# A change to a kernel

A Trainium2 kernel in raw Bass. Each change is traced through the code before it is run; then its result is given, and at the end why.

## The inputs

From the reference program:

~~~python
kernel_name = 'mk_macaron_d1_jaxref_r8_05fe4f'
~~~

The reference program's inputs, by name, type and shape:

~~~text
L0_attn_x: float32 [8, 512, 128]
L0_attn_Wq: float32 [128, 128]
L0_attn_Wk: float32 [128, 64]
L0_attn_Wv: float32 [128, 64]
L0_attn_Wo: float32 [128, 128]
L0_attn_head_scales: float32 [8]
L0_attn_head_dirs: float32 [8, 3]
L0_ffn_gate_w: float32 [16, 128]
L0_ffn_w1: float32 [16, 128, 512]
L0_ffn_w2: float32 [16, 512, 128]
~~~

## The kernel

This version passes the check below. Parts that the changes do not touch are left out, as marked.

~~~python
from contextlib import ExitStack
import numpy as np
import concourse.bass as bass
from concourse import mybir
F32 = mybir.dt.float32
BF16 = mybir.dt.bfloat16
I32 = mybir.dt.int32
ALU = mybir.AluOpType
ACT = mybir.ActivationFunctionType
X = mybir.AxisListType.X
P = 128
B, T, D = 8, 512, 128
TOKENS = B * T
TILES = TOKENS // P
TB = T // P
H, KV, HD = 8, 4, 16
G = H // KV
SINKS = 4
E, FF = 16, 512
CAP = 320
PAIRS = E // 2
HALF = P // 2
PC = 2 * CAP // P
EARLY = 3
FC = FF // P
ROW = D + 4
MEAN, RSTD, WEIGHT, TOKEN = D, D + 1, D + 2, D + 3
NOWHERE = 8000.0
EPS = 1e-5
SCALE = 0.25
MASKED = -1e30
PAYS = 4
RG = P // KV
HEADS = H + KV
SINK_FROM = 2
ST = TB - SINK_FROM
def constants():
# ... lines 38 to 40 left out
    def add(name, a):
        a = np.ascontiguousarray(a, np.float32).reshape(P, -1)
        tabs[name] = a
        cols[name] = a.shape[1]
# ... lines 45 to 54 left out
    row = np.arange(P)[:, None]
    sink_of = np.where(p % RG < SINKS, p % RG, -1)
    own_kv = (row // RG == np.arange(KV)[None, :]) & (row % RG < SINKS)
    add("own_kv", np.broadcast_to(own_kv[:, :, None], (P, KV, 2 * HD)))
    add("repeat", sink_of[None, :] == row)
    add("sink_rows", np.repeat((row // RG == np.arange(KV)[None, :]) & (row % RG < HD), SINKS, 1))
    add("sink_rows1", np.repeat((row // RG == np.arange(KV)[None, :]) & (row % RG <= HD), SINKS, 1))
    tabs16, cols16 = {}, {}
    def addh(name, a):
        tabs16[name] = np.ascontiguousarray(a, np.float32).reshape(P, -1)
        cols16[name] = tabs16[name].shape[1]
    addh("identb", np.eye(P))
    prev = np.where(p[None, :] > q[:, None], 0.0, MASKED)
    own = np.where(p[None, :] <= q[:, None], 0.0, MASKED)
    addh("window", np.concatenate([prev, own], 1))
    addh("turned_window", np.concatenate([prev.T, own.T], 1))
    prev_sinks = np.where(p[None, :] < SINKS, 0.0, prev)
    addh("window1", np.concatenate([prev_sinks, own], 1))
    addh("turned_window1", np.concatenate([prev_sinks.T, own.T], 1))
    addh("rolled_window", np.roll(np.concatenate([prev.T, own.T], 1), HALF, 0))
    addh("rolled_window1", np.roll(np.concatenate([prev_sinks.T, own.T], 1), HALF, 0))
    addh("upto", p[:, None] <= p[None, :])
    addh("ones", np.ones((P, P)))
    at, ath, o = {}, {}, 0
    for k, c in cols.items():
        at[k] = (o, o + c)
        o += c
    o = 0
    for k, c in cols16.items():
        ath[k] = (o, o + c)
        o += c
    bf16 = mybir.dt.np(BF16)
    return np.concatenate(list(tabs.values()), 1), at, np.concatenate(list(tabs16.values()), 1).astype(bf16), ath
class Count:
    def __init__(self, sem):
        self.sem, self.base, self.local, self.turn = sem, 0, 0, None
    def enter(self, turn, per):
        self.base, self.local, self.turn, self.per = self.value(), 0, turn, per
    def leave(self, turns):
        assert self.local == self.per, (self.sem, self.local, self.per)
        self.base, self.local, self.turn = self.base + turns * self.per, 0, None
    def value(self):
        at = self.base + self.local
        return at if self.turn is None else self.turn * self.per + at
    def up(self):
        self.local += 1
        return self.value()
class Bank:
    def __init__(self):
        self.last = None
    def take(self, eng, i, sem, reads, wait=lambda eng, s, value: eng.wait_ge(s, value)):
        if self.last is not None:
            s, value, at = self.last
            v = value(at if isinstance(at, int) == isinstance(i, int) else i - 1)
            if not isinstance(v, int) or v > 0:
                wait(eng, s, v)
        self.last = (sem, reads, i)
    def drain(self, eng, i):
        s, value, at = self.last
        eng.wait_ge(s, value(at if isinstance(at, int) else i - 1))
def macaron(nc, x, Wq, Wk, Wv, Wo, head_scales, head_dirs, gate_w, w1, w2, out):
    cf, at, ch, ath = constants()
# ... lines 117 to 119 left out
    slots_d = [nc.dram_tensor(f"slots{i}", (E * CAP, ROW), F32, kind="Internal").ap() for i in range(2)]
    x1_d = nc.dram_tensor("x1", (TOKENS, D), F32, kind="Internal").ap()
# ... lines 122 to 129 left out
    with ctx:
        def sb(name, shape, dt=F32):
            return ctx.enter_context(nc.sbuf_tensor(name, shape, dt))
        def sem(name):
            return ctx.enter_context(nc.semaphore(name))
# ... lines 135 to 137 left out
        tab16 = {k: cht[:, a:b] for k, (a, b) in ath.items()}
# ... lines 139 to 185 left out
        amv = sb("amv", [P, TB, 2])
        aveps = sb("aveps", [P, TB])
        arstd = sb("arstd", [P, TB])
        anbias = sb("anbias", [P, TB])
        an = sb("an", [P, TB, D])
        anT = sb("anT", [P, TB, P])
        qkv = sb("qkv", [P, TB, H + KV, HD])
        vall = sb("vall", [P, TILES, KV, HD])
        vaug = sb("vaug", [P, TB, KV, 2 * HD])
        roped = sb("roped", [P, TB, HEADS, HD])
        qk = [sb(f"qk{i}", [P, TB, HEADS, RG]) for i in range(3)]
        rtmp = sb("rtmp", [P, TB, H + KV, HD])
        dprod = sb("dprod", [P, TB, H, 3])
        dsum = sb("dsum", [P, TB, H])
        dscaled = sb("dscaled", [P, TB, H])
        qkT = sb("qkT", [P, TB, 3 * P])
        qnT = [sb(f"qnT{i}", [P, G, P]) for i in range(2)]
        ksink = sb("ksink", [P, KV * SINKS])
        mx = sb("mx", [P, H])
        junk = sb("junk", [P, H, 2 * P], BF16)
        nsink = sb("nsink", [P, H])
        ksinkb = sb("ksinkb", [P, KV, RG])
        psT = [sb(f"psT{i}", [P, G * P]) for i in range(2)]
        vsink = [sb(f"vsink{i}", [P, P]) for i in range(2)]
        probs = [sb(f"probs{i}", [P, KV, G, 2, P]) for i in range(2)]
        ou = sb("ou", [P, G, P])
        rden = sb("rden", [P, G, KV])
        on = sb("on", [P, D])
        oT = sb("oT", [P, P])
        sc = [ctx.enter_context(nc.psum_tensor(f"sc{i}", [P, 2, 512], F32)) for i in range(2)]
        b4, b5, b6, b7 = (ctx.enter_context(nc.psum_tensor(f"b{i}", [P, 512], F32)) for i in (4, 5, 6, 7))
        hid = [sc[0][:, 0, 0:CAP], sc[0][:, 1, 0:CAP], sc[1][:, 0, 0:CAP], sc[1][:, 1, 0:CAP]]
        yps = [b6[:, 0:CAP], b7[:, 0:CAP]]
        b7r, b7s, b7v = b7[:, D:2 * D], b7[:, 2 * D:2 * D + H * SINKS], b7[:, 3 * D:4 * D]
# ... lines 220 to 277 left out
        qk_copied = sem("qk_copied")
# ... lines 279 to 298 left out
        N_WEIGHTS = 8
        def wait(eng, s, value):
            if not isinstance(value, int) or value > 0:
                eng.wait_ge(s, value)
        def wait_apart(eng, s, value):
            if isinstance(value, int):
                return wait(eng, s, value)
            value = eng.to_reg(value)
            eng.wait_ge(tables_in, 48)
            eng.wait_ge(s, value)
        def has(i, n):
            return not isinstance(i, int) or 0 <= i < n
        def sweep(eng, step, start, lo, hi, stop, counts=()):
            for i in range(start, lo):
                step(i)
            with eng.Fori(lo, hi) as i:
                for c, per in counts:
                    c.enter(i - lo, per)
                step(i)
            for c, per in counts:
                c.leave(hi - lo)
            for i in range(hi, stop):
                step(i)
        def sweep2(eng, step, start, lo, hi, stop, counts=()):
            for i in range(start, lo):
                step(i, i // 2, i % 2)
            with eng.Fori(lo // 2, hi // 2) as j:
                for c, per in counts:
                    c.enter(j - lo // 2, per)
                for u in range(2):
                    step(j * 2 + u, j, u)
            for c, per in counts:
                c.leave((hi - lo) // 2)
            for i in range(hi, stop):
                step(i, i // 2, i % 2)
        E_LO, E_HI = 1, PAIRS - 1
        E2_LO, E2_HI = 2, PAIRS - 2
        HALVES = (range(0, TB // 2), range(TB // 2, TB))
        LAST = 2 * B - 1
        def scattered_of(b):
            return scattered[b % PAYS], 16 * TB * ((B + b) // PAYS)
        def tiles(n, k):
            return xall[:, bass.ds(n, k), :]
        def rotate(v, link, u, bb, turn=lambda: None):
            half, h = HD // 2, HEADS
            two = slice(2 * u, 2 * u + 2)
            v.memset(qk[bb % 3][:, two, 0:H, HD:HD + 1], 0.0)
            v.tensor_tensor(roped[:, two], qkv[:, two], cos4[:, two].unsqueeze(2).to_broadcast([P, 2, h, HD]), ALU.mult)
            v.tensor_tensor(rtmp[:, two, :, 0:half], qkv[:, two, :, half:], sin4[:, two, 0:half].unsqueeze(2).to_broadcast([P, 2, h, half]), ALU.mult)
            link(v.tensor_tensor(rtmp[:, two, :, half:], qkv[:, two, :, 0:half], sin4[:, two, half:].unsqueeze(2).to_broadcast([P, 2, h, half]), ALU.mult))
            turn()
            v.tensor_tensor(qk[bb % 3][:, two, :, 0:HD], roped[:, two], rtmp[:, two], ALU.add).then_inc(a_roped, 1)
        def sink_tile(b, t):
            return b * ST + t - SINK_FROM
        block = ctx.enter_context(nc.Block())
        @block.sync
        def _(sp):
            def load(b):
                wait(sp, x_in[b % 2], 16 * (b // 2))
                sp.dma_start(xall[:, TB * b:TB * (b + 1), :], x_b[b]).then_inc(x_in[b % 2], 16)
# ... lines 359 to 378 left out
            for g in range(G):
                sp.dma_start(dirs[:, KV * g:KV * (g + 1), :],
                             head_dirs.rearrange("(j g) c -> g j c", g=G)[g].unsqueeze(0).to_broadcast([P, KV, 3])).then_inc(weights_in, 16)
            sp.dma_start(hs[:, :], head_scales.unsqueeze(0).to_broadcast([P, H])).then_inc(weights_in, 16)
            sp.dma_start(x1_d, x_rows).then_inc(x_copied, 16)
            def experts(phase):
# ... lines 385 to 428 left out
        def _(pe):
            mm, turn = nc.tensor.matmul, nc.tensor.transpose
            bank4, bank5, bank6, bank7 = Bank(), Bank(), Bank(), Bank()
            def warm(n, into=sc[1][:, 1, :]):
                for _ in range(n):
                    mm(into, identb, cht[:, 0:512], start=True, stop=True)
# ... lines 435 to 437 left out
            def beside(eng, s, value):
                pass
            def r_turn(g, i, g_of, bank, ps, normed, ts=range(TB)):
                bank.take(pe, i, r_xnT, lambda i: g_of(i) + 1)
                for t in ts:
                    pe.wait_ge(r_xn, normed + (t + 1))
                    last = turn(ps[:, P * t:P * (t + 1)], xn[:, t, :], ident)
                last.then_inc(r_turned, 1)
            def r_logit(g, i, g_of, bank, ps, ts=range(TB), free=lambda eng, s, value: eng.wait_ge(s, value)):
                pe.wait_ge(r_xnT, g + 1)
                bank.take(pe, i, r_diff, lambda i: g_of(i) + 1, free)
                for t in ts:
                    last = mm(ps[:, E * t:E * (t + 1)], xnT[:, t, :], gwT[:, :], start=(t == ts[0]), stop=(t == ts[-1]), skip_group_check=True)
                last.then_inc(r_logits, 1)
            def r_ranks(g, i, g_of, bank, ps, ts=range(TB)):
                n = len(ts)
                pe.wait_ge(r_onehot, g + 1)
                if bank is not None:
                    bank.take(pe, i, r_based, lambda i: g_of(i) + 1)
                mm(ps[:, 0:n * E], tab16["upto"], onehot[:, ts[0]:ts[0] + n].rearrange("p t e -> p (t e)"), start=True, stop=False, skip_group_check=True)
                for t in range(n):
                    last = mm(ps[:, E * (t + 1):E * (n + 1)].rearrange("p (t e) -> p t e", e=E), tab16["ones"],
                              onehot[:, ts[0] + t:ts[0] + t + 1, :].to_broadcast([P, n - t, E]), start=False, stop=(t == n - 1), skip_group_check=True)
                last.then_inc(r_rank, 1)
            def route_step(k):
                if has(k + 1, B):
                    r_turn(k + 1, k, lambda i: i + 1, bank4, b4, (k + 1) * TB)
                if has(k, B):
                    r_ranks(k, k, lambda i: i, bank7, b7r)
                if has(k + 1, B):
                    r_logit(k + 1, k, lambda i: i + 1, bank5, b5)
            for k in range(-1, B):
                route_step(k)
            def experts(phase):
                g0 = PAIRS * phase
                def turn_in(p):
                    g = p + g0
                    wait(pe, e_rows, (max(g - 2, g0) if isinstance(p, int) else g - 2) * PC)
                    n = EARLY if isinstance(p, int) and p == 0 else 4
                    for c in range(PC):
                        pe.wait_ge(e_xn, g * PC + (c + 1))
                        last = turn(b4[:, P * c:P * (c + 1)] if c < n else b5[:, P * (c - n):P * (c - n + 1)], en[:, c, :], ident)
                        if n == EARLY and c == n - 1:
                            last.then_inc(e_early, 1)
                    last.then_inc(e_turned, 1)
                def up(p, a):
                    g = p + g0
                    pe.wait_ge(w1_in[a], (g + 1) * 16)
                    if a == 0:
                        pe.wait_ge(e_xT, g + 1)
                        if isinstance(p, int) and p == 0:
                            pe.wait_ge(e_early_xT, phase + 1)
                    for f in range(FC):
                        wait(pe, e_gelu, (g * 2 + a - 1) * FC + f + 1)
                        mm(hid[f], w1s[a][:, P * f:P * (f + 1)], enT[:, :, HALF * a:HALF * (a + 1)],
                           start=True, stop=True).then_inc(e_hid, 1)
                def down(p, a):
                    g = p + g0
                    pe.wait_ge(w2_in[a], (g + 1) * 16)
                    wait(pe, e_yT[a], g)
                    for f in range(FC):
                        pe.wait_ge(e_gelu, (g * 2 + a) * FC + f + 1)
                        last = mm(yps[a], w2s[a][:, f, :], hT[a][:, f, :], start=(f == 0), stop=(f == FC - 1))
                    last.then_inc(e_yps[a], 1)
                def turn_back(p):
                    g = p + g0
                    for a in range(2):
                        pe.wait_ge(e_yT[a], g + 1)
                    if has(p + 2, PAIRS):
                        pe.wait_ge(e_xT, g + 3)
                    else:
                        pe.wait_ge(e_rows, g * PC)
                    for c in range(PC):
                        last = turn(b4[:, P * c:P * (c + 1)] if c < 4 else b5[:, 0:P], yT[:, c, :], ident)
                    last.then_inc(e_back, 1)
                def step(p):
# ... lines 514 to 525 left out
                    if has(p, PAIRS):
                        down(p, 0)
                    if has(p - 1, PAIRS) and not (isinstance(p, int) and p == PAIRS - 1):
                        turn_back(p - 1)
                pe.wait_ge(scattered[PAYS - 1], 16 * TB * (B // PAYS) * (1 + phase))
                warm(8)
                sweep(pe, step, -1, E_LO, E_HI, PAIRS + 1)
            bank4.drain(pe, 0)
            bank5.drain(pe, 0)
            bank6.drain(pe, 0)
            bank7.drain(pe, 0)
            experts(0)
            pe.wait_ge(e_gelu, 2 * PAIRS * FC)
            pe.wait_ge(e_rows, PAIRS * PC)
            for a in range(2):
                pe.wait_ge(e_yT[a], PAIRS)
            pe.wait_ge(weights_in, 16 * N_WEIGHTS)
            pe.wait_ge(weights_scaled, 1)
            warm(40)
            def a_turn(bb, b):
                bank6.take(pe, b, a_xnT, lambda b: b + 4)
                for t in range(TB):
                    pe.wait_ge(a_xn, bb * TB + (t + 1))
                    last = turn(b6[:, P * t:P * (t + 1)], an[:, t, :], ident)
                last.then_inc(a_turned, 1)
            def a_project(bb, b, half):
                pe.wait_ge(a_xnT, bb + 1)
                bank6.take(pe, b, a_qkv_copied, lambda b: (b + 2) * 2 + half + 1)
                for u in range(2):
                    last = mm(b6[:, 2 * D * u:2 * D * (u + 1)], anT[:, 2 * half + u, :], wqkv[:, :],
                              start=(u == 0), stop=(u == 1), skip_group_check=True)
                last.then_inc(a_qkv, 1)
            def turn_qk(n, t, bb, b, d):
                pe.wait_ge(a_bent, bb * 2 + t // 2 + 1)
                bank4.take(pe, b, qk_copied, lambda b: b * TB + d + 1)
                for i in range(3):
                    last = turn(b4[:, P * i:P * (i + 1)], qk[bb % 3][:, t, KV * i:KV * (i + 1), :].rearrange("p h c -> p (h c)"), ident)
                last.then_inc(qk_turned, 1)
            def turn_qn(n, t, b):
                pe.wait_ge(nm_ready, n + 1)
                bank6.take(pe, b, qn_copied, lambda b: b * TB + t + 1)
                for g in range(G):
                    last = turn(b6[:, P * g:P * (g + 1)], qk[b % 3][:, t, KV * g:KV * (g + 1), :].rearrange("p h c -> p (h c)"), ident)
                last.then_inc(qn_turned, 1)
            def masks(n, t, h, maxed):
                wait(pe, s_maxed, maxed)
                for jj in range(2):
                    bank = sc[h][:, jj, :].rearrange("p (g k) -> p g k", g=G)
                    table = tab16[("rolled_window" if jj else "turned_window") + ("1" if t == 1 else "")]
                    for c in range(KV):
                        lo, hi = RG * c if t else P, P + RG * (c + 1)
                        at = (RG * c + HALF * jj) % P
                        mm(bank[RG * c:RG * (c + 1), :, lo:hi], identb[at:at + RG, at:at + RG],
                           table[at:at + RG, lo:hi].unsqueeze(1).to_broadcast([RG, G, hi - lo]),
                           start=True, stop=False, skip_group_check=True)
            def score(t, j, g):
                lo = 0 if t else P
                rows_j = slice(RG * j, RG * (j + 1))
                bank = sc[j // 2][:, j % 2, :].rearrange("p (g k) -> p g k", g=G)
                return mm(bank[:, g, lo:2 * P], qkT[rows_j, t, P * g:P * (g + 1)],
                          qkT[rows_j, t - 1:t + 1, G * P:] if t else qkT[rows_j, t, G * P:],
                          start=(g == 0), stop=(g == G - 1), skip_group_check=True)
            def turned_score(t, j, kb):
                rows_j = slice(RG * j, RG * (j + 1))
                bank = sc[j // 2][:, j % 2, :].rearrange("p (g b q) -> p g b q", b=2, g=G)
                return mm(bank[:, :, kb], qkT[rows_j, t - 1 + kb, G * P:], qnT[t % 2][rows_j], start=False, stop=(kb == 1), skip_group_check=True)
            def both_scores(c, tc, k, t, h):
                fresh_half, old_half = has(c, TILES), has(k, TILES)
                if old_half:
                    pe.wait_ge(qn_copied, k + 1)
                    masks(k, t, 1 - h, c * 2 + h if fresh_half else c * 2)
                if fresh_half:
                    pe.wait_ge(qk_copied, c + 1)
                    if c == 1:
                        pe.wait_ge(s_maxed, 1 + h)
                    wait(pe, st_exp, c * 2 - 3 + h)
                for i in range(2):
                    for jj in range(2):
                        if fresh_half:
                            last_s = score(tc, 2 * h + jj, i)
                            if i and jj:
                                last_s.then_inc(s_ready, 1)
                    for jj in range(2):
                        if old_half and (i or t):
                            last_t = turned_score(t, 2 * (1 - h) + jj, i)
                            if i and jj:
                                last_t.then_inc(st_ready, 1)
            def sink_scores(t, b, free):
                pe.wait_ge(a_ksink, b + 1)
                bank7.take(pe, b, nm_ready, lambda b: b * TB + t + 1, free)
                for g in range(G):
                    last = mm(b7s[:, KV * SINKS * g:KV * SINKS * (g + 1)], qkT[:, t, P * g:P * (g + 1)], ksink[:, :],
                              start=(g == 0), stop=(g == G - 1), skip_group_check=True)
                last.then_inc(sink_ready, 1)
            def turned_sinks(k, t, b):
                pe.wait_ge(qn_copied, k + 1)
                bank4.take(pe, b, ps_exp, lambda b: sink_tile(b, t) + 1)
                mm(b4[:, 0:G * P], ksinkb[:, :, :].rearrange("p j s -> p (j s)"), qnT[t % 2][:].rearrange("p g q -> p (g q)"), start=True, stop=True).then_inc(ps_ready, 1)
            def sink_values(b, free):
                bank7.take(pe, b, a_vsink, lambda b: b + 1, free)
                pe.wait_ge(v_copied, b * TB + 1)
                mm(b7v, tab["repeat"][0:SINKS, :],
                   vaug[0:SINKS, 0].rearrange("p j c -> p (j c)"), start=True, stop=True).then_inc(a_vs, 1)
            def values(n, t):
                pe.wait_ge(v_copied, n + 1)
                wait(pe, u_copied, n)
                wait(pe, o_normed, n)
# ... lines 633 to 641 left out
            def sink_product(t, bb):
                pe.wait_ge(ps_exp, sink_tile(bb, t) + 1)
                pe.wait_ge(a_vsink, bb + 1)
                mm(b5[:, 0:G * P], vsink[bb % 2][:, :], psT[t % 2][:, :], start=False, stop=True, skip_group_check=True).then_inc(pv_ready, 1)
            def turn_sums(n):
                pe.wait_ge(u_copied, n + 1)
                for g in range(G):
                    last = turn(b5[:, P * (G + g):P * (G + g + 1)], ou[:, g, :], ident)
                last.then_inc(u_turned, 1)
            def turn_out(n, b, d, t=0):
                pe.wait_ge(o_normed, n + 1)
                if t >= SINK_FROM:
                    pe.wait_ge(o_copied, n)
                else:
                    bank4.take(pe, b, o_copied, lambda b: b * TB + d + 1)
                turn(b4[:, 3 * P:4 * P], on[:, :], ident).then_inc(o_turned, 1)
            def project(n, b, d):
                pe.wait_ge(o_copied, n + 1)
                bank7.take(pe, b, x_added, lambda b: b * TB + d + 1)
                mm(b7[:, 0:D], oT[:, :], wo[:, :], start=True, stop=True).then_inc(wo_ready, 1)
            def step(b):
                for t in range(TB):
# ... lines 664 to 759 left out
        def _(act):
            act.wait_ge(gw_turned, 1)
            nc.scalar.copy(gwT[:, :], b6[:, 0:E]).then_inc(gw_copied, 1)
            def normalise(n0, dst, r, nb, done, which=range(TB)):
                for t in which:
                    nc.scalar.activation(dst[:, t, :], tiles(n0 + t, 1).rearrange("p a d -> p (a d)"), ACT.Identity,
                                         scale=r[:, t:t + 1], bias=nb[:, t:t + 1]).then_inc(done, 1)
            def r_norm_wait(g):
                wait_apart(act, r_turned, min(g, LAST))
                wait_apart(act, r_shift, g + 1)
            def r_copy(g, ps=b4, ts=range(TB)):
                act.wait_ge(r_turned, g + 1)
                wait(act, r_logits, min(g, LAST))
                nc.scalar.copy(xnT[:, ts[0]:ts[-1] + 1].rearrange("p t c -> p (t c)"), ps[:, P * ts[0]:P * (ts[-1] + 1)]).then_inc(r_xnT, 1)
            def r_exps(g, ts=range(TB)):
                act.wait_ge(r_diff, g + 1)
                some = slice(ts[0], ts[-1] + 1)
                nc.scalar.activation(lexp[:, some].rearrange("p t e -> p (t e)"), ldiff[:, some].rearrange("p t e -> p (t e)"), ACT.Exp).then_inc(r_exp, 1)
            def r_pay(b, ts=range(TB)):
                act.wait_ge(*scattered_of(b))
                nc.scalar.copy(pay[b % PAYS][:, ts[0]:ts[-1] + 1, 0:D], tiles(b * TB + ts[0], len(ts))).then_inc(r_payx, 1)
            def route_step(k):
                if has(k + 1, B):
                    r_norm_wait(k + 1)
                    normalise((k + 1) * TB, xn, rstd[k + 1], nbias, r_xn)
                    r_copy(k + 1)
                if has(k, B):
                    r_exps(k)
                    act.wait_ge(x_in[k % 2], 16 * (k // 2 + 1))
                    wait(act, scattered[k % PAYS], 16 * TB * (k // PAYS))
                    nc.scalar.copy(pay[k % PAYS][:, :, 0:D], tiles(k * TB, TB)).then_inc(r_payx, 1)
            for k in range(-1, B):
                route_step(k)
            def experts(phase):
# ... lines 794 to 796 left out
                wait(act, e_hid, g0 * (2 * FC))
                nc.scalar.copy(enT[:, EARLY:, :].rearrange("p c q -> p (c q)"), b5[:, 0:P * (PC - EARLY)]).then_inc(e_xT, 1)
                def gelus(p, a):
                    g = p + g0
                    wait(act, e_yps[a], g)
                    for f in range(FC):
                        act.wait_ge(e_hid, (g * 2 + a) * FC + f + 1)
                        nc.scalar.activation(hT[a][:, f, :], hid[f], ACT.Gelu_apprx_tanh).then_inc(e_gelu, 1)
                def y_copy(p, a):
                    g = p + g0
                    act.wait_ge(e_yps[a], g + 1)
                    wait(act, e_back, g)
                    nc.scalar.copy(yT[:, :, HALF * a:HALF * (a + 1)], yps[a].rearrange("p (c q) -> p c q", c=PC)).then_inc(e_yT[a], 1)
                def step(p):
                    if has(p, PAIRS):
                        gelus(p, 0)
                    if has(p - 1, PAIRS):
                        y_copy(p - 1, 1)
                    if has(p, PAIRS):
                        gelus(p, 1)
                        y_copy(p, 0)
# ... lines 818 to 821 left out
            def a_norm_wait(bb):
                wait_apart(act, a_turned, bb)
                wait_apart(act, a_shift, bb + 1)
            def qkv_copy(bb, half):
                act.wait_ge(a_qkv, bb * 2 + half + 1)
                wait(act, a_roped, bb * 2)
                ps = b6[:, :].rearrange("p (u h d) -> p u h d", u=2, d=HD)
                nc.scalar.copy(qkv[:, 2 * half:2 * half + 2], ps[:, :, 0:H + KV])
                nc.scalar.copy(vall[:, bass.ds(bb * TB + 2 * half, 2)].rearrange("p u k d -> p u (k d)"),
                               b6[:, :].rearrange("p (u c) -> p u c", u=2)[:, :, D + KV * HD:]).then_inc(a_qkv_copied, 1)
            def sums_copy(f):
                act.wait_ge(pv_ready, f + 1)
                wait(act, u_turned, f)
                nc.scalar.copy(ou[:].rearrange("p g q -> p (g q)"), b5[:, 0:G * P]).then_inc(u_copied, 1)
            def out_copy(f):
                act.wait_ge(o_turned, f + 1)
                wait(act, wo_ready, f)
                nc.scalar.copy(oT[:, :], b4[:, 3 * P:4 * P]).then_inc(o_copied, 1)
            def qk_copy(d, td):
                act.wait_ge(qk_turned, d + 1)
                nc.scalar.copy(qkT[:, td, :], b4[:, 0:3 * P]).then_inc(qk_copied, 1)
            def qn_copy(k, t):
                act.wait_ge(qn_turned, k + 1)
                nc.scalar.copy(qnT[t % 2][:].rearrange("p g q -> p (g q)"), b6[:, 0:G * P]).then_inc(qn_copied, 1)
            def exps(k, t, h):
                act.wait_ge(st_ready, k * 2 + h + 1)
                wait(act, pv_ready, k - 1)
                if t:
                    nc.scalar.activation(probs[t % 2][:, 2 * h:2 * h + 2].rearrange("p j g b q -> p j (g b q)"),
                                         sc[h][:], ACT.Exp).then_inc(st_exp, 1)
                else:
                    nc.scalar.activation(probs[0][:, 2 * h:2 * h + 2, :, 1].rearrange("p j g q -> p (j g) q"),
                                         sc[h][:].rearrange("p j (g b q) -> p (j g) b q", g=G, b=2)[:, :, 1], ACT.Exp).then_inc(st_exp, 1)
            def sink_exps(k, t, b):
                act.wait_ge(ps_ready, sink_tile(b, t) + 1)
                wait(act, pv_ready, k - 1)
                nc.scalar.activation(psT[t % 2][:, :], b4[:, 0:G * P], ACT.Exp).then_inc(ps_exp, 1)
            def anT_copy(bb):
                act.wait_ge(a_turned, bb + 1)
                wait(act, a_qkv, bb * 2)
                nc.scalar.copy(anT[:].rearrange("p t c -> p (t c)"), b6[:, :]).then_inc(a_xnT, 1)
            def step(b):
                for t in range(TB):
# ... lines 865 to 943 left out
        def _(dve):
            v = nc.vector
            chain = Count(vec_chain)
            def link(ins, wait=wait):
                ins.then_inc(vec_chain, 1)
                wait(dve, vec_chain, chain.up())
            def mark(ins):
                ins.then_inc(vec_chain, 1)
                return chain.up()
            def need(value):
                wait(dve, vec_chain, value)
            def fresh_ranks():
                v.tensor_copy(base[:, :], tab["base"])
                link(v.tensor_copy(tok_now[:, :], tab["token"]))
            def bn_stats(n0, st, ts):
                for t in ts:
                    ins = v.bn_stats(st[:, t, :], tiles(n0 + t, 1).rearrange("p a d -> p (a d)"))
                mark(ins)
            def aggregate(st, m, ve, done, ts=range(TB)):
                some = slice(ts[0], ts[-1] + 1)
                need(chain.value())
                for t in ts:
                    ins = v.bn_aggr(m[:, t, :], st[:, t, :])
                link(ins)
                v.tensor_scalar(ve[:, some], m[:, some, 1], EPS, None, ALU.add).then_inc(done, 1)
            def means(n0, st, m, ve, done, ts=range(TB)):
                bn_stats(n0, st, ts)
                aggregate(st, m, ve, done, ts)
            def shift(m, r, nb, done, ts=range(TB)):
                some = slice(ts[0], ts[-1] + 1)
                v.scalar_tensor_tensor(nb[:, some], m[:, some, 0], -1.0, r[:, some], ALU.mult, ALU.mult).then_inc(done, 1)
            def r_shift_of(g, s, ts=range(TB)):
                dve.wait_ge(r_rstd, g + 1)
                wait(dve, r_xn, min(g, LAST) * TB)
                shift(mv[s], rstd[s], nbias, r_shift, ts)
            def r_route(g, s, n, before, ps, ts=range(TB)):
                n_ts, some = len(ts), slice(ts[0], ts[-1] + 1)
                logits = ps[:, ts[0] * E:(ts[-1] + 1) * E].rearrange("p (t e) -> p t e", e=E)
                dve.wait_ge(r_logits, g + 1)
                largest = mark(v.tensor_reduce(lmax[:, some], logits, X, ALU.max))
                need(largest)
                v.tensor_tensor(ldiff[:, some], logits, lmax[:, some].unsqueeze(2).to_broadcast([P, n_ts, E]), ALU.subtract).then_inc(r_diff, 1)
                dve.wait_ge(r_diff, g + 1)
                candidates = mark(v.scalar_tensor_tensor(cand[:, some], ldiff[:, some], 0.0, tab["descend"].unsqueeze(1).to_broadcast([P, n_ts, E]), ALU.is_equal, ALU.mult))
                need(candidates)
                chosen = mark(v.tensor_reduce(first[:, some], cand[:, some], X, ALU.max))
                need(chosen)
                v.tensor_tensor(onehot[:, some], cand[:, some], first[:, some].unsqueeze(2).to_broadcast([P, n_ts, E]), ALU.is_equal).then_inc(r_onehot, 1)
                wait(dve, scattered[s], before)
                v.tensor_copy(pay[s][:, some, MEAN], mv[n][:, some, 0])
                v.tensor_copy(pay[s][:, some, RSTD], rstd[n][:, some])
                v.tensor_copy(pay[s][:, some, TOKEN], tok_now[:, some])
                v.tensor_scalar(tok_now[:, some], tok_now[:, some], float(T), None, ALU.add)
            def r_places(g, ps=b7r, ts=range(TB)):
                n_ts, some = len(ts), slice(ts[0], ts[-1] + 1)
                dve.wait_ge(r_rank, g + 1)
                link(v.tensor_tensor(place[:, some], ps[:, 0:n_ts * E].rearrange("p (t e) -> p t e", e=E),
                                     base[:, :].unsqueeze(1).to_broadcast([P, n_ts, E]), ALU.add))
                v.tensor_tensor(base[:, :], ps[:, n_ts * E:(n_ts + 1) * E], base[:, :], ALU.add).then_inc(r_based, 1)
            def r_own(g, ts=range(TB)):
                some = slice(ts[0], ts[-1] + 1)
                v.tensor_tensor(place[:, some], place[:, some], onehot[:, some], ALU.mult)
                dve.wait_ge(r_exp, g + 1)
                v.tensor_reduce(lsum[:, some], lexp[:, some], X, ALU.add)
                return mark(v.tensor_scalar(limit[:, some], first[:, some], -float(CAP), float((E + 1) * CAP), ALU.mult, ALU.add))
            def r_slot(g, s, own, ts=range(TB)):
                some = slice(ts[0], ts[-1] + 1)
                need(own)
                slotted = mark(v.tensor_reduce(slot[:, some], place[:, some], X, ALU.add))
                doubled = mark(v.tensor_scalar(lsum[:, some], lsum[:, some], 2.0, None, ALU.mult))
                need(slotted)
                link(v.tensor_tensor(valid[:, some], slot[:, some], limit[:, some], ALU.is_lt))
                v.reciprocal(pay[s][:, some, WEIGHT], lsum[:, some])
                link(v.scalar_tensor_tensor(slot[:, some], slot[:, some], NOWHERE, valid[:, some], ALU.subtract, ALU.mult))
                v.tensor_scalar(slot_i[s][:, some], slot[:, some], NOWHERE, None, ALU.add).then_inc(r_slots, 1)
            def r_place(g, s, ps=b7r, ts=range(TB)):
                r_places(g, ps, ts)
                r_slot(g, s, r_own(g, ts), ts)
            def r_means(k):
                dve.wait_ge(x_in[k % 2], 16 * (k // 2 + 1))
                means(k * TB, stats, mv[k], veps[k], r_var)
# ... lines 1025 to 1043 left out
            def experts(phase):
# ... lines 1045 to 1058 left out
                def copy_in(p):
                    g = p + g0
                    if isinstance(p, int) and p == 0:
                        dve.wait_ge(e_early, phase + 1)
                        wait(dve, e_hid, g * (2 * FC))
                        v.tensor_copy(enT[:, 0:EARLY, :].rearrange("p c q -> p (c q)"), b4[:, 0:P * EARLY]).then_inc(e_early_xT, 1)
                        return
                    dve.wait_ge(e_turned, g + 1)
                    wait(dve, e_hid, g * (2 * FC))
                    v.tensor_copy(enT[:, 0:4, :].rearrange("p c q -> p (c q)"), b4[:, :])
                    v.tensor_copy(enT[:, 4, :], b5[:, 0:P]).then_inc(e_xT, 1)
                def add_back(p, u, before):
                    g = p + g0
                    wait(dve, e_scattered[u], before * (16 * PC))
                    r = rows[:, bass.ds(p, 1)].rearrange("p a c w -> p (a c) w")
                    v.tensor_copy(ytok[u][:, :], r[:, :, TOKEN])
                    dve.wait_ge(e_back, g + 1)
                    for c in range(PC):
                        v.scalar_tensor_tensor(yrow[u][:, c, :], b4[:, P * c:P * (c + 1)] if c < 4 else b5[:, 0:P],
                                               r[:, c, WEIGHT:WEIGHT + 1], r[:, c, 0:D], ALU.mult, ALU.add).then_inc(e_rows, 1)
                def step(p, j, u):
                    if has(p + 1, PAIRS):
                        norm(p + 1)
                        copy_in(p + 1)
                    if has(p - 1, PAIRS):
                        add_back(p - 1, (u + 1) % 2, j + (u - 1) + g0 // 2)
# ... lines 1085 to 1091 left out
            def maxima(n, t, h):
                wait_apart(dve, s_ready, n * 2 + h + 1)
                if not h:
                    wait(dve, nm_ready, n)
                lo = 0 if t else P
                table = tab16["window1" if t == 1 else "window"]
                for i in range(H // 2):
                    jj, g = i // G, i % G
                    head = KV * g + 2 * h + jj
                    ins = v.tensor_tensor_reduce(junk[:, head, lo:], sc[h][:, jj, 2 * P * g + lo:2 * P * (g + 1)], table[:, lo:],
                                                 scale=1.0, scalar=MASKED, op0=ALU.add, op1=ALU.max, accum_out=mx[:, head:head + 1])
                ins.then_inc(s_maxed, 1)
            sinks = b7s.rearrange("p (h s) -> p h s", s=SINKS)
            def least(n, t, b):
                dve.wait_ge(s_maxed, n * 2 + 2)
                nm = qk[b % 3][:, t, 0:H, HD]
                if t >= SINK_FROM:
                    dve.wait_ge(sink_ready, sink_tile(b, t) + 1)
                    link(v.tensor_reduce(nsink[:, :], sinks, X, ALU.max, negate=True))
                    v.scalar_tensor_tensor(nm, mx[:, :], -1.0, nsink[:, :], ALU.mult, ALU.min).then_inc(nm_ready, 1)
                else:
                    v.tensor_scalar(nm, mx[:, :], -1.0, None, ALU.mult).then_inc(nm_ready, 1)
            def sink_keys(b):
                dve.wait_ge(qk_copied, b * TB + 1)
                wait(dve, sink_ready, b * ST)
                wait(dve, ps_ready, b * ST)
                k0 = qkT[:, 0, G * P:G * P + SINKS].unsqueeze(1).to_broadcast([P, KV, SINKS])
                v.tensor_tensor(ksinkb[:, :, 0:SINKS], k0, tab["sink_rows1"].rearrange("p (j s) -> p j s", s=SINKS), ALU.mult)
                v.tensor_tensor(ksink[:, :].rearrange("p (j s) -> p j s", s=SINKS), k0,
                                tab["sink_rows"].rearrange("p (j s) -> p j s", s=SINKS), ALU.mult).then_inc(a_ksink, 1)
            def bend(bb, two=slice(0, TB), roped_by=2):
                dve.wait_ge(a_roped, bb * 2 + roped_by)
                n = two.stop - two.start
                q3 = qk[bb % 3][:, two, 0:H, 0:3]
                d4 = dirs[:].unsqueeze(1).to_broadcast([P, n, H, 3])
                link(v.tensor_tensor(dprod[:, two], q3, d4, ALU.mult))
                link(v.tensor_reduce(dsum[:, two], dprod[:, two], X, ALU.add))
                link(v.tensor_tensor(dscaled[:, two], dsum[:, two], hs4[:].rearrange("p g j -> p (g j)").unsqueeze(1).to_broadcast([P, n, H]), ALU.mult))
                link(v.tensor_tensor(dprod[:, two], dscaled[:, two].unsqueeze(3).to_broadcast([P, n, H, 3]), d4, ALU.mult))
                v.tensor_tensor(q3, q3, dprod[:, two], ALU.add).then_inc(a_bent, n // 2)
            def add(n):
                dve.wait_ge(wo_ready, n + 1)
                xf = tiles(n, 1).rearrange("p a d -> p (a d)")
                v.tensor_tensor(xf, b7[:, 0:D], xf, ALU.add).then_inc(x_added, 1)
            def output(n):
                dve.wait_ge(u_turned, n + 1)
                o5 = b5[:, G * P:2 * G * P].rearrange("p (g j u d) -> p g j u d", g=G, u=2, d=HD)
                link(v.reciprocal(rden[:], o5[:, :, :, 1, 0]))
                wait(dve, o_turned, n)
                v.tensor_tensor(on[:, :].rearrange("p (j g d) -> p g j d", g=G, d=HD), o5[:, :, :, 0],
                                rden[:].unsqueeze(3).to_broadcast([P, G, KV, HD]), ALU.mult).then_inc(o_normed, 1)
            def r_means_half(h):
                dve.wait_ge(x_added, (B - 1) * TB + HALVES[h][-1] + 1)
                dve.wait_ge(r_xn, LAST * TB)
                means((B - 1) * TB, stats, mv[1], veps[1], r_var, HALVES[h])
            def a_stats(bb):
                dve.wait_ge(x1_in, (bb + 1) * 16)
                bn_stats(bb * TB, astats, range(TB))
            def a_means(bb):
                a_stats(bb)
                wait(dve, a_xn, bb * TB)
                aggregate(astats, amv, aveps, a_var)
            def a_shift_of(bb):
                dve.wait_ge(a_rstd, bb + 1)
                shift(amv, arstd, anbias, a_shift)
# ... lines 1157 to 1170 left out
            def sink_rows_of(b):
                dve.wait_ge(a_vs, b + 1)
                wait(dve, pv_ready, (b - 1) * TB)
                v.tensor_tensor(vsink[b % 2][:, :], b7v, tab["own_kv"], ALU.mult).then_inc(a_vsink, 1)
# ... lines 1175 to 1249 left out
        def _(pool):
            gp = nc.gpsimd
            chain = Count(pool_chain)
            def link(ins):
                ins.then_inc(pool_chain, 1)
                pool.wait_ge(pool_chain, chain.up())
# ... lines 1256 to 1263 left out
            def rstds(g, ve, r, var, done):
                pool.wait_ge(var, g + 1)
                gp.tensor_tensor(r[:, :], ve[:, :], nhalf[:, 0], ALU.pow).then_inc(done, 1)
            def rstds_of_two(g):
                pool.wait_ge(r_var, g + 2)
                gp.tensor_tensor(rstd_b[:, g:g + 2], veps_b[:, g:g + 2], nhalf[:], ALU.pow).then_inc(r_rstd, 2)
            def scatter(g, s, phase, which=range(TB)):
                wait_apart(pool, r_slots, g + 1)
                wait_apart(pool, r_payx, g + 1)
                for t in which:
                    gp.indirect_dma_start(out=slots_d[phase], out_offset=bass.IndirectOffsetOnAxis(ap=slot_i[s][:, t:t + 1], axis=0),
                                          in_=pay[s][:, t, :], in_offset=None, bounds_check=E * CAP - 1, oob_is_err=False).then_inc(scattered[s], 16)
            for k in range(3):
                rstds(k, veps[k], rstd[k], r_var, r_rstd)
# ... lines 1278 to 1284 left out
            def experts(phase):
                g0 = PAIRS * phase
                to = out_rows if phase else x1_d
                def step(p, j, u):
                    for c in range(PC):
                        wait_apart(pool, e_rows, (p + g0) * PC + (c + 1))
                        gp.indirect_dma_start(out=to, out_offset=bass.IndirectOffsetOnAxis(ap=ytok[u][:, c:c + 1], axis=0),
                                              in_=yrow[u][:, c, :], in_offset=None, bounds_check=TOKENS - 1, oob_is_err=False).then_inc(e_scattered[u], 16)
                sweep2(pool, step, 0, E2_LO, E2_HI, PAIRS)
            pool.wait_ge(x_copied, 16)
            experts(0)
            def rope(bb, u):
                wait(pool, a_bent, bb * 2)
                wait(pool, qn_turned, (bb - 2) * TB)
                pool.wait_ge(a_qkv_copied, bb * 2 + u + 1)
                if bb:
                    rotate(gp, link, u, bb)
                else:
                    rotate(gp, link, u, 0, lambda: pool.wait_ge(a_roped, 1))
            def value_rows(d):
                pool.wait_ge(a_qkv_copied, d // TB * 2 + 2)
                wait(pool, pv_ready, d - 2)
                gp.tensor_copy(vaug[:, d % TB, :, 0:HD], vall[:, bass.ds(d, 1)].rearrange("p a k d -> p (a k) d")).then_inc(v_copied, 1)
            def opening():
                rstds(0, aveps, arstd, a_var, a_rstd)
                rstds(1, aveps, arstd, a_var, a_rstd)
                pool.wait_ge(a_bent, 1)
                rope(0, 1)
                value_rows(0)
                value_rows(1)
                rstds(2, aveps, arstd, a_var, a_rstd)
                rope(1, 0)
                rope(1, 1)
                rstds(3, aveps, arstd, a_var, a_rstd)
# ... lines 1319 to 1340 left out
            def rstds_of_half(h):
                ts = HALVES[h]
                pool.wait_ge(r_var, LAST + h + 1)
                gp.tensor_tensor(rstd[1][:, ts[0]:ts[-1] + 1], veps[1][:, ts[0]:ts[-1] + 1], nhalf[:, 0, ts[0]:ts[-1] + 1], ALU.pow).then_inc(r_rstd, 1)
            def closing():
                rstds_of_half(0)
                scatter(LAST - 1, (B - 2) % PAYS, 1, (0,))
                rstds_of_half(1)
                scatter(LAST - 1, (B - 2) % PAYS, 1, (1, 2, 3))
                for h in range(2):
                    scatter(LAST + h, (B - 1) % PAYS, 1, HALVES[h])
# ... lines 1352 to 1357 left out
_INS = ["L0_attn_x", "L0_attn_Wq", "L0_attn_Wk", "L0_attn_Wv", "L0_attn_Wo", "L0_attn_head_scales", "L0_attn_head_dirs",
        "L0_ffn_gate_w", "L0_ffn_w1", "L0_ffn_w2"]
def kernel(**inputs):
# ... lines 1361 to 1366 left out
    for name in _INS:
        a = _np.ascontiguousarray(inputs[name])
        arrays[f"in_{name}"] = a
        args.append(nc.dram_tensor(f"in_{name}", a.shape, _mybir.dt.from_np(a.dtype), kind="ExternalInput").ap())
    out = nc.dram_tensor("out", (B, T, D), F32, kind="ExternalOutput").ap()
# ... lines 1372 to 1375 left out
~~~

## The check

Each version is built for the chip and then run in the instruction-level simulator with its race detector on. The run must end, and the outputs must be finite and agree with the reference within bounds. A version can fail by a data race, a semaphore race, a deadlock, NaN or inf, wrong values, a read of memory that it has not written, or a refusal by the build. The simulator fills memory that was never written with NaN and refuses most reads of bytes that still belong to an earlier tile. The race detector takes semaphore waits and drains, with what follows from them, as order. Queue order serves between TensorE's matmuls and transposes, except in the row-tile case below; on another engine it does not order a compute instruction's write after an earlier compute instruction's read, whatever the distance. It also counts as data races, when nothing orders them, two engines on one PSUM bank and 32-partition quadrant, reads included; two matmuls from different row tiles of one tiling mode into one bank and quadrant; and two Pool instructions in which different Q7 cores both read or both write the same 16 partitions, the cores being counted from each operand's start partition. A wait on an engine's compute instruction covers its earlier compute instructions. Most reads of SBUF or PSUM bytes last written under another tensor's name are refused, padding included.

## Change 1, to the kernel above

~~~diff
--- before.py
+++ after.py
@@ -198,7 +198,7 @@
         dprod = sb("dprod", [P, TB, H, 3])
         dsum = sb("dsum", [P, TB, H])
         dscaled = sb("dscaled", [P, TB, H])
-        qkT = sb("qkT", [P, TB, 3 * P])
+        qkT = sb("qkT", [P, G + 1, TB, P])
         qnT = [sb(f"qnT{i}", [P, G, P]) for i in range(2)]
         ksink = sb("ksink", [P, KV * SINKS])
         mx = sb("mx", [P, H])
@@ -541,7 +541,9 @@
                 pe.wait_ge(e_yT[a], PAIRS)
             pe.wait_ge(weights_in, 16 * N_WEIGHTS)
             pe.wait_ge(weights_scaled, 1)
-            warm(40)
+            for h in range(2):
+                for jj in range(2):
+                    warm(10, sc[h][:, jj, :])
             def a_turn(bb, b):
                 bank6.take(pe, b, a_xnT, lambda b: b + 4)
                 for t in range(TB):
@@ -579,16 +581,24 @@
                            table[at:at + RG, lo:hi].unsqueeze(1).to_broadcast([RG, G, hi - lo]),
                            start=True, stop=False, skip_group_check=True)
             def score(t, j, g):
-                lo = 0 if t else P
                 rows_j = slice(RG * j, RG * (j + 1))
                 bank = sc[j // 2][:, j % 2, :].rearrange("p (g k) -> p g k", g=G)
-                return mm(bank[:, g, lo:2 * P], qkT[rows_j, t, P * g:P * (g + 1)],
-                          qkT[rows_j, t - 1:t + 1, G * P:] if t else qkT[rows_j, t, G * P:],
-                          start=(g == 0), stop=(g == G - 1), skip_group_check=True)
-            def turned_score(t, j, kb):
+                keys = qkT[rows_j, G, max(t - 1, 0):t + 1].rearrange("p t k -> p (t k)")
+                skipped = 0 if t else P
+                for c in range(KV):
+                    lo, hi = (RG * c if t > 1 else 0) if t else P, P + RG * (c + 1)
+                    last = mm(bank[RG * c:RG * (c + 1), g, lo:hi], qkT[rows_j, g, t, RG * c:RG * (c + 1)], keys[:, lo - skipped:hi - skipped],
+                              start=(g == 0), stop=(g == G - 1), skip_group_check=True)
+                return last
+            def turned_score(t, j, i):
                 rows_j = slice(RG * j, RG * (j + 1))
-                bank = sc[j // 2][:, j % 2, :].rearrange("p (g b q) -> p g b q", b=2, g=G)
-                return mm(bank[:, :, kb], qkT[rows_j, t - 1 + kb, G * P:], qnT[t % 2][rows_j], start=False, stop=(kb == 1), skip_group_check=True)
+                bank = sc[j // 2][:, j % 2, :].rearrange("p (g b q) -> p g b q", g=G, b=2)
+                for c in range(KV):
+                    kb = i if c < KV // 2 or not t else 1 - i
+                    lo, hi = (RG * c, P) if kb else (0, P if t == 1 and c == 0 else RG * (c + 1))
+                    last = mm(bank[RG * c:RG * (c + 1), :, kb, lo:hi], qkT[rows_j, G, t - 1 + kb, RG * c:RG * (c + 1)], qnT[t % 2][rows_j][:, :, lo:hi],
+                              start=False, stop=(i == 1), skip_group_check=True)
+                return last
             def both_scores(c, tc, k, t, h):
                 fresh_half, old_half = has(c, TILES), has(k, TILES)
                 if old_half:
@@ -614,7 +624,7 @@
                 pe.wait_ge(a_ksink, b + 1)
                 bank7.take(pe, b, nm_ready, lambda b: b * TB + t + 1, free)
                 for g in range(G):
-                    last = mm(b7s[:, KV * SINKS * g:KV * SINKS * (g + 1)], qkT[:, t, P * g:P * (g + 1)], ksink[:, :],
+                    last = mm(b7s[:, KV * SINKS * g:KV * SINKS * (g + 1)], qkT[:, g, t, :], ksink[:, :],
                               start=(g == 0), stop=(g == G - 1), skip_group_check=True)
                 last.then_inc(sink_ready, 1)
             def turned_sinks(k, t, b):
@@ -839,7 +849,7 @@
                 nc.scalar.copy(oT[:, :], b4[:, 3 * P:4 * P]).then_inc(o_copied, 1)
             def qk_copy(d, td):
                 act.wait_ge(qk_turned, d + 1)
-                nc.scalar.copy(qkT[:, td, :], b4[:, 0:3 * P]).then_inc(qk_copied, 1)
+                nc.scalar.copy(qkT[:, :, td, :], b4[:, 0:3 * P].rearrange("p (i k) -> p i k", i=G + 1)).then_inc(qk_copied, 1)
             def qn_copy(k, t):
                 act.wait_ge(qn_turned, k + 1)
                 nc.scalar.copy(qnT[t % 2][:].rearrange("p g q -> p (g q)"), b6[:, 0:G * P]).then_inc(qn_copied, 1)
@@ -1115,7 +1125,7 @@
                 dve.wait_ge(qk_copied, b * TB + 1)
                 wait(dve, sink_ready, b * ST)
                 wait(dve, ps_ready, b * ST)
-                k0 = qkT[:, 0, G * P:G * P + SINKS].unsqueeze(1).to_broadcast([P, KV, SINKS])
+                k0 = qkT[:, G, 0, 0:SINKS].unsqueeze(1).to_broadcast([P, KV, SINKS])
                 v.tensor_tensor(ksinkb[:, :, 0:SINKS], k0, tab["sink_rows1"].rearrange("p (j s) -> p j s", s=SINKS), ALU.mult)
                 v.tensor_tensor(ksink[:, :].rearrange("p (j s) -> p j s", s=SINKS), k0,
                                 tab["sink_rows"].rearrange("p (j s) -> p j s", s=SINKS), ALU.mult).then_inc(a_ksink, 1)
~~~

### Trace

1. Hunks in order.
 - `qkT` goes from `[P, TB, 3 * P]` to `[P, G + 1, TB, P]`; the size stays 1536 fp32 a partition.
 - `warm(40)` into `sc[1][:, 1, :]` becomes `warm(10, ...)` into each of the four `sc` banks.
 - `score` splits one 128-column product into four of 32 columns (c = 0..3), each with its own key range.
 - `turned_score` splits in the same way, with its own `kb`, `lo` and `hi`.
 - `sink_scores`, `qk_copy` and `sink_keys` index the new `qkT` layout. No semaphore is added or removed.

2. Layout. `qk_copy` writes `qkT[:, :, td, :]` from `b4[:, 0:3 * P]` viewed as (i k): i = 0, 1 are the query groups and i = 2 holds the keys. Readers take `qkT[:, g, t, :]`, `qkT[rows_j, G, ...]` and `qkT[:, G, 0, 0:SINKS]`, which are the same values as before. `keys` merges two neighbouring t of 128 each, and these are contiguous, so the merge is legal. The `qk_copied` waits are untouched. This closes.

3. Warm. Each matmul writes a full 512-column bank from the 128-row `identb`. Who else uses these banks? `hid` is read by the gelus, and `pe.wait_ge(e_gelu, 2 * PAIRS * FC)` stands before the warm, so those reads are over. Every bank now holds finite data over all 512 columns. This closes.

4. `score` ranges. At t = 0, c = 0: lo, hi = 128, 160, with keys 0:32 after `skipped`. At t = 1, c = 2: 0, 224. At t = 3, c = 3: 96, 256. `maxima` reads all of `lo:2P` over 128 partitions, so some columns are not rewritten. Do they matter? For previous keys, a row q >= 32c allows only p > q, so columns below 32c are masked; t = 1 keeps the full width for the sinks. For own keys, columns from 32(c + 1) up exceed every q of the quadrant. The skipped cells hold finite old data, from the warm or from earlier products and masks of about -1e30, and MASKED is added. A maximum is not moved by them. g = 0 with `start` clears quadrant c's bits over the bank, and g = 1 without it overwrites its own columns. This closes on values.

5. `turned_score` ranges. At c = 1, t = 2: i = 0 gives kb 0, columns 0:64; i = 1 gives kb 1, columns 32:128. The mask for c = 1 covers 32:192, which is previous 32:128 and own 0:64. The union covers both halves. Mask-only cells hold MASKED; score-only cells have clear bits after the mask's `start=True` and are overwritten; overlaps accumulate. At c = 3 the order of kb is swapped, but both still occur. At t = 0 only i = 1 runs, and kb is 1 for every c. For t = 1, c = 0 the previous part is 0:128, which the sinks need. Values close.

6. Row tiles. A 32-row by 32-column operand occupies one 32x32 tile of the array. Did the change alter the mode shared with `masks`? The mask product is `identb[at:at + RG, at:at + RG]` with `at = (RG * c + HALF * jj) % P`: row tile (c + 2jj) % 4, output quadrant c, already 32x32. The old turned score had 32 rows and a 128-wide stationary operand, `qkT[rows_j, ..., G * P:]`, so its mode was 32x128 and differed from the mask's. The new one has stationary `qkT[rows_j, G, t - 1 + kb, RG * c:RG * (c + 1)]`, 32x32, in row tile j and output quadrant c.

7. Numbers. Take the call with h = 1, which handles old half 0. For jj = 0, j = 2 * (1 - 1) + 0 = 0 and the bank is `sc[0][:, 0, :]`. The mask for c = 1 has at = 32, so row tile 1, writing partitions 32..63. The turned score for c = 1 has `rows_j` = 0:32, so row tile 0, writing the same partitions of the same bank. They overlap in columns too: the mask takes 32:192, the kb = 0 score 0:64. For jj = 1, j = 1, the mask for c = 0 has at = 64, row tile 2, against row tile 1. Only one c in each bank has matching tiles, for example c = 0 in the first.

8. Is there an order between them? Both are on the TensorE queue. The Trainium skill's PSUM page says that different row tiles may not access one bank at the same time and that software must synchronise them, with silently wrong sums or a collision as the result. The check likewise lets queue order fail across row tiles. A wait between the mask and the score would have to depend on a PE instruction at or after that mask.

9. Waits in `both_scores` after `masks`: `pe.wait_ge(qk_copied, c + 1)` depends on `turn_qk`, whose `qk_turned` is issued outside this call and before it. `s_maxed` depends on `s_ready` from earlier scores. `wait(pe, st_exp, c * 2 - 3 + h)` depends on `exps`, hence on `st_ready` of earlier turned scores. At h = 1 the value is 2c - 2, reached by an earlier tile half; this call's own `st_ready` is incremented only after the turned scores. The mask products carry no `then_inc` at all. No wait between the masks and the turned score depends on an instruction at or after the masks.

10. Could a product of another mode stand between and separate them? Within the call only the fresh `score` products come in between, and they are now 32x32 as well. When the fresh half is absent there is nothing at all. So the pair is unordered in every call that has an old half. At t = 0 the same holds for i = 1, with mask columns 128:160 for c = 0 and likewise for the others; in bank `sc[0][:, 0]`, c = 1 again has row tile 1 against 0.

11. Other row-tile pairs. `score` and `turned_score` use the same j for a given bank (`sc[j // 2][:, j % 2]`), so those agree. Masks after an earlier score of the bank are ordered by `s_maxed`, since `maxima` waits on `s_ready`. Different column quadrants of one bank are separate accesses. `warm` and `sink_scores` use 128-row operands and are in another mode. Only the mask and turned-score pair fails.

12. Weighing. Layout, ranges, stale columns and accumulation bits hold up. The lines of `step` that call `both_scores` are left out, but the mask and the score sit in one function with its waits printed. The expected failure is a PSUM data race, first met at the first old half, on every schedule: 32x32 masks from row tile (c + 2jj) % 4 and 32x32 scores from row tile j in one bank and quadrant, with queue order alone.

Verdict before the run: it fails with a data race (chance of passing: 8 in 100).

### Result

The version failed with a data race.

~~~text
PsumBankConflict: PSUM bank conflict (core 0): PE WRITE(sc0) and the earlier PE WRITE(sc0) both use PSUM bank 0, partitions 32-63, and nothing orders them: the earlier instruction is PE instruction #458 and engine PE is only synchronized with PE instructions through #452. PSUM collision: two Tensor Engine matmuls from different row tiles (stationary operands at SBUF partitions 32 and 0, tiling mode 32x32) write the same PSUM bank quadrant (partitions 32-63 and 32-63) without ordering. The PE array runs different row tiles of one tiling mode concurrently; on trn2 this is NRT error 1004 (PSUM_COLLISION) at 4 or more fp32 columns per matmul and silently wrong sums at 1-2 columns.
Prior Instruction I-900 :  PE Matmult out=[dt.float32@sc0_set+32896:[[1024, 32], [256, 2], [1, 64]]] in=[dt.bfloat16@cht_set+61952:[[1920, 32], [0, 2], [1, 64]], dt.bfloat16@cht_set+61472:[[1920, 32], [1, 32]]] start_tensor_calc=True stop_tensor_calc=False tile_size=(32, 32) tile_position=(32, 32) 
Current Instruction I-926 :  PE Matmult out=[dt.float32@sc0_set+32928:[[1024, 32], [256, 2], [1, 96]]] in=[dt.float32@qnT0_set+32:[[256, 32], [128, 2], [1, 96]], dt.float32@qkT_set+1056:[[1536, 32], [1, 32]]] start_tensor_calc=False stop_tensor_calc=True tile_size=(32, 32) tile_position=(0, 32) 
~~~

## Trying a fix

Steps 6 to 10 found this. The earlier write I-900 is the mask for c = 1, stationary partition 32; the current I-926 is `turned_score` for c = 1, kb 1, partition 0. Both are 32x32 into sc0, partitions 32-63. A repair can use different tiling modes, equal row tiles, a wait or an explicit drain.

~~~diff
--- before.py
+++ after.py
@@ -574,11 +574,8 @@
                 for jj in range(2):
                     bank = sc[h][:, jj, :].rearrange("p (g k) -> p g k", g=G)
-                    table = tab16[("rolled_window" if jj else "turned_window") + ("1" if t == 1 else "")]
-                    for c in range(KV):
-                        lo, hi = RG * c if t else P, P + RG * (c + 1)
-                        at = (RG * c + HALF * jj) % P
-                        mm(bank[RG * c:RG * (c + 1), :, lo:hi], identb[at:at + RG, at:at + RG],
-                           table[at:at + RG, lo:hi].unsqueeze(1).to_broadcast([RG, G, hi - lo]),
-                           start=True, stop=False, skip_group_check=True)
+                    table = tab16["turned_window" + ("1" if t == 1 else "")]
+                    lo = 0 if t else P
+                    mm(bank[:, :, lo:], identb, table[:, lo:].unsqueeze(1).to_broadcast([P, G, 2 * P - lo]),
+                       start=True, stop=False, skip_group_check=True)
             def score(t, j, g):
                 rows_j = slice(RG * j, RG * (j + 1))
~~~

One 128-row identity product now masks each bank, as `warm` does, so mask and 32x32 score no longer share a tiling mode. The unrolled table gives each partition its own row; the added cells are all allowed ones and receive 0, so sums stay right. The product spans at most 512 columns. The remaining risks are a detector that treats mixed modes as unordered, and a fault in the narrowed scores that this race hid. Passing is likely. Chance of passing: 85 in 100.

The patched version passed the check.

The pass confirms the new mask product together with the whole change in the simulator; the patched version was not run on a chip. The patch cures the fault: a 128-row mask shares no tiling mode with the 32x32 scores, which stay narrow. It gives up the masks' own split into 32x32 tiles and their shorter column ranges. Restoring the 128-wide stationary operand in `turned_score` would take back part of the change.

## Why change 1 failed

The Trainium skill's PSUM page gives the deciding rule: different row tiles of one tiling mode must not access one bank and quadrant at once, and software must order them. Before the change, the turned score's 128-wide stationary operand gave it another mode than the masks had, and that protected these lines.

A chip would be harmed: the page measured error 1004 from 4 columns per matmul, and these have 64 and 96 per group.

The trace in hindsight. Steps 6 to 10 decided it: equal mode, unequal row tile, no wait that covers the mask. Step 10's t = 0 case, c = 1 in `sc[0][:, 0]`, is the very pair in the message. The patched version's pass settles, in the simulator, the doubts on layout, warm, `score` ranges and stale columns in steps 2 to 4, and on the `turned_score` ranges in step 5, there with a mask that covers all the columns the exps read. Step 9 leans on the left-out `step` for which tile reaches `st_exp` 2c - 2.

To carry over. When a change alters the rows or columns of a matmul's stationary operand, compare its tiling mode and row tile with every other matmul that writes the same bank and quadrant with no wait between the two that covers the earlier one. Equal modes with different row tiles need such a wait or an explicit drain; a difference of mode that used to keep the pair apart may be gone.
